# A change to a kernel

A Trainium2 kernel in raw Bass. Each change is traced through the code before it is run; then its result is given, and at the end why.

## The inputs

From the reference program:

~~~python
kernel_name = 'mk_hybrid_d1_jaxref_r8_f8b460'
~~~

The reference program's inputs, by name, type and shape:

~~~text
L0_attn_a_x: float32 [4, 1024, 128]
L0_attn_a_Wqkv: float32 [128, 384]
L0_attn_a_bqkv: float32 [384]
L0_attn_a_Wout: float32 [128, 128]
L0_attn_a_bout: float32 [128]
L0_attn_b_W_qkv: float32 [128, 384]
L0_attn_b_b_qkv: float32 [384]
L0_attn_b_W_out: float32 [128, 128]
L0_attn_b_b_out: float32 [128]
L0_ffn_w_gate: int32 [384, 128]
L0_ffn_w_up: int32 [384, 128]
L0_ffn_w_down: int32 [128, 384]
~~~

## The kernel

This version passes the check below. Parts that the changes do not touch are left out, as marked.

~~~python
# ... lines 1 to 3 stand in the diff
from concourse.alu_op_type import AluOpType as ALU
ACT = mybir.ActivationFunctionType
F32 = mybir.dt.float32
BF16 = mybir.dt.bfloat16
I32 = mybir.dt.int32
AX_X = mybir.AxisListType.X
P = 128
B, S, E, H = 4, 1024, 128, 16
HD = E // H
HIDDEN = 384
FB = HIDDEN // P
EPS = 1e-5
DEQUANT = 1.0 / 127.0
# ... lines 17 to 22 stand in the diff
CHUNKS = B * S // CHUNK
KB = S // P
HG = 4
GROUPS = H // HG
WINDOWS = B * GROUPS
PARTS = 3
PD = PARTS * HD
TERMS = PARTS * PD
SHIFT_ROW = 96
SHIFT_PARTS = 2
VH = HD + 1
VW = KB * HG * VH
VPAD = 32 - VH
BUFS = 3
RING = 3
# ... lines 38 to 44 stand in the diff
        for f in range(2):
            for j in range(KB):
                c0 = max(0, j * P - f * CHUNK) if causal else 0
                if c0 < CHUNK:
# ... lines 49 to 52 left out
        stream = []
        for f in range(2):
            for qb in range(TPC):
                for c in range(HG):
                    width = (TPC * f + qb + 1) * P if causal else S
                    for kh in range(2):
                        w = min(width - kh * CHUNK, CHUNK)
# ... lines 60 to 66 stand in the diff
        total_c, total_s = sum(x[4] for _, x in jobs), sum(slots)
        placed, k, done_c, done_s = [], 0, 0, 0
        for w in slots:
            done_s += w
            slot = []
# ... lines 72 to 79 left out
        for i, (dw, s) in enumerate(self.turn_steps):
            if (dw, s) == (0, self.half_end[0] + 2):
                self.turn_ends[i].append((0, "norm", 0))
            if (dw, s) == (1, 1):
                self.turn_ends[i].append((0, "norm", 1))
# ... lines 85 to 106 stand in the diff
    out_tiles = out.rearrange("b (t p) e -> p (b t) e", p=P)
    KPARTS = 2 * PARTS - 1
    STORES = (PARTS + KPARTS) * SEM_DMA
    LOADS = 3 * PARTS * SEM_DMA
    q_parts = nc.dram_tensor("q_parts", [WINDOWS, HG, PD, S], BF16, kind="Internal").ap()
    k_parts = nc.dram_tensor("k_parts", [WINDOWS, HG, KPARTS * HD, S], BF16, kind="Internal").ap()
    with ExitStack() as ctx:
        def sb(name, shape, dt):
            return ctx.enter_context(nc.sbuf_tensor(name, shape, dt))
        def sem(name):
            return ctx.enter_context(nc.semaphore(name))
        psum = ctx.enter_context(nc.psum_tensor("psum", [P, 8, CHUNK], F32))
# ... lines 119 to 122 left out
        xn = sb("xn", [P, 2, TPC, E], F32)
# ... lines 124 to 131 left out
        qop = sb("qop", [P, BUFS, 2, HG, CHUNK], BF16)
        kop = sb("kop", [P, BUFS, HG, S], BF16)
        probs = sb("probs", [P, PROBS, 2, CHUNK], F32)
# ... lines 135 to 137 left out
        zeros = sb("zeros", [P, HG * TPC], F32)
        shift = sb("shift", [P, 2, SHIFT_PARTS, HG * TPC], BF16)
# ... lines 140 to 147 left out
        wqkv = sb("wqkv", [P, 2, 3, E], F32)
        wout = sb("wout", [P, 2, E], F32)
        bias_row = sb("bias_row", [1, 2, 4, E], F32)
        bqk = sb("bqk", [P, 2, 2], F32)
        bvo = sb("bvo", [P, 2, 2, E], F32)
        early = probs[:].rearrange("p u h q -> p (u h q)")
        wsize = 3 * FB * P
        wint = early[:, 0:wsize].bitcast(I32).rearrange("p (k c d) -> p k c d", k=3, c=FB)
        wflt = early[:, wsize:2 * wsize].rearrange("p (k c d) -> p k c d", k=3, c=FB)
        wqkv_raw = early[:, 2 * wsize:2 * wsize + 6 * E].rearrange("p (l n) -> p l n", l=2)
        bias_raw = early[0:1, 2 * wsize + 6 * E:2 * wsize + 12 * E].rearrange("p (l n) -> p l n", l=2)
        wffn = sb("wffn", [P, 3, FB, P], F32)
        ident = sb("ident", [P, P], F32)
        ident_bf = sb("ident_bf", [P, P], BF16)
# ... lines 162 to 173 stand in the diff
        moment_steps = [sem(f"moment_steps{k}") for k in range(2)]
        var_ready = [sem(f"var_ready{k}") for k in range(2)]
        rstd_ready = [sem(f"rstd_ready{k}") for k in range(2)]
        xn_ready = [sem(f"xn_ready{k}") for k in range(2)]
        xt_psum = [sem(f"xt_psum{k}") for k in range(2)]
        xt_ready = [sem(f"xt_ready{k}") for k in range(2)]
# ... lines 180 to 184 left out
        v_ready = sem("v_ready")
        parts_stored = [sem(f"parts_stored{p}") for p in range(2)]
# ... lines 187 to 196 left out
        scores_ready = sem("scores_ready")
        probs_ready = sem("probs_ready")
        sums_done = sem("sums_done")
# ... lines 200 to 206 left out
        x_mid = sem("x_mid")
# ... lines 208 to 213 left out
        def wait(eng, s, value):
            if isinstance(value, int) and value <= 0:
                return
            eng.wait_ge(s, value)
# ... lines 218 to 222 left out
        def pipeline(eng, body, first=0):
# ... lines 224 to 228 left out
            for n in range(CHUNKS - 2, CHUNKS):
                body(n, n % 2, n)
        def stages(layer, m):
            return m + 2 < CHUNKS, 0 <= m + 1 < CHUNKS, m >= 0, m >= 0 and layer == 0
# ... lines 233 to 261 stand in the diff
                    rows = slice(s * PD, (s + 1) * PD)
                    for f in range(2):
                        src = q_parts[bass.ds(w, 1), :, :, f * CHUNK:(f + 1) * CHUNK]
                        sp.dma_start(qop[rows, buf, f], src.rearrange("o h r t -> r (o h) t")).then_inc(operands_loaded[buf], SEM_DMA)
# ... lines 266 to 286 stand in the diff
                        load_operands(w + 2, (buf + 2) % BUFS)
                    unit = unit_base + plan.units_before
                    for end in ends:
# ... lines 290 to 298 left out
            for c in range(CHUNKS):
                sp.wait_ge(x_new, CHUNKS + c + 1)
                sp.dma_start(out_tiles[:, c * TPC:(c + 1) * TPC, :], x[:, c * TPC:(c + 1) * TPC, :]).then_inc(stored, SEM_DMA)
# ... lines 302 to 321 stand in the diff
                nc.gpsimd.tensor_tensor(moments[:, at, 1], moments[:, at, 5], power[:], ALU.pow).then_inc(rstd_ready[k], 1)
            def third_part(g, buf):
# ... lines 324 to 332 stand in the diff
                third_part(n, buf)
            pipeline(pool, first_chunk)
            for layer, plan in enumerate(PLANS):
                pool.wait_ge(v_ready, (layer + 1) * CHUNKS)
                sums_base = layer * WINDOWS * PLANS[0].n
                half_base = layer * 2 * WINDOWS
                def copy_v(w, buf):
                    nc.gpsimd.tensor_copy(vwin[:, buf, :], v[:, bass.ds(w * VW, VW + VPAD)]).then_inc(vwin_ready, 1)
                def split_shift(w, f):
                    half = half_base + 2 * w + f
                    pool.wait_ge(negmax_ready, half + 1)
                    nc.gpsimd.tensor_tensor(shift[:, f, 0, :], negmax[:, f, :], zeros[:], ALU.add).then_inc(shift_begun, 1)
                    pool.wait_ge(shift_begun, half + 1)
# ... lines 346 to 353 stand in the diff
                    if copy:
                        pool.wait_ge(sums_done, sums_base + w * plan.n + 1)
                        copy_v(w + 2, (buf + 2) % BUFS)
# ... lines 357 to 361 left out
                for w in range(WINDOWS - 1 - BUFS, WINDOWS - 1):
                    turn(w, w % BUFS, plan.turn_ends, w + 2 < WINDOWS)
                turn(WINDOWS - 1, (WINDOWS - 1) % BUFS, plan.last_ends, False)
                pool.wait_ge(att_ready, half_base + 2 * WINDOWS + 2)
# ... lines 366 to 391 stand in the diff
                nc.scalar.copy(xt[:, buf, :], psum[:, bank, :]).then_inc(xt_ready[0], 1)
            def take_qk(layer, g, buf, banks):
                for t in range(2):
                    act.wait_ge(qkv_psum, 3 * g + t + 1)
                    if t == 0:
                        wait(act, rem_ready, g - 1)
                        wait(act, parts_stored[buf], (g - buf) * (STORES // 2))
                    src, bias = psum[:, banks + t, :], bqk[:, layer, t:t + 1]
                    nc.scalar.activation(qk[:, buf, t, :], src, ACT.Identity, bias=bias).then_inc(qk_ready, 1)
                    nc.scalar.activation(parts[:, buf, 0, t, :], src, ACT.Identity, bias=bias).then_inc(qk_ready, 1)
# ... lines 402 to 405 left out
                take_qk(0, n, buf, 2 + 3 * buf)
            pipeline(act, first_chunk)
            for layer, plan in enumerate(PLANS):
# ... lines 409 to 426 stand in the diff
                def copy_unit(w, kind, f, unit, static_unit):
                    bank = 2 * (static_unit % 2)
                    act.wait_ge(scores_ready, unit + 1)
                    if kind == "shift":
                        rows = SHIFT_PARTS * HG * TPC
                        nc.scalar.copy(shift_rows[:, f, :], psum[0:rows, bank, 0:P // 2].bitcast(BF16)).then_inc(probs_ready, 1)
                    else:
                        act.wait_ge(att_ready, half_base + 2 * w + f + 1)
                        src = psum[:, bank, :].rearrange("p (t h m) -> p t h m", t=TPC, h=HG)[:, :, :, 0:VH]
# ... lines 436 to 442 stand in the diff
                            copy_sums(w, 1)
                        unit, static_unit = unit + 2, static_unit + 2
                        for jw, kind, f in end:
# ... lines 446 to 458 stand in the diff
                unit += last * plan.units_turn
                unit, _ = turn(last, last_buf, plan.turn_steps[:plan.n - plan.turn], plan.last_ends, unit, unit)
                copy_sums(last, 1)
                copy_unit(last, "norm", 1, unit, unit)
                def silu(g, buf, c):
                    act.wait_ge(gate_up_psum, 2 * FB * g + 2 * c + 1)
                    if c == 0:
                        wait(act, down_psum, g)
                    nc.scalar.activation(hid[:, c, :], psum[:, 2 + 2 * (c % 2), :], ACT.Silu).then_inc(silu_ready, 1)
                def middle(n, buf, m):
# ... lines 469 to 482 left out
                    if out_stage:
                        act.wait_ge(xt_psum[1], g + 3)
                        wait(act, gate_up_psum, 2 * FB * (g + 2))
                        nc.scalar.copy(ffn_xt[:], psum[:, 0, :]).then_inc(xt_ready[1], 1)
                pipeline(act, middle, -2)
# ... lines 488 to 499 stand in the diff
                    col = bass.ds(n * TPC + t, 1)
                    ins = nc.vector.bn_stats(st[:, t, :], x[:, col, :].rearrange("p o e -> p (o e)"))
                ins.then_inc(moment_steps[k], 1)
# ... lines 503 to 514 left out
            def normalise(k, at, n, count, out, before):
                dve.wait_ge(rstd_ready[k], count + 1)
                wait(dve, xt_psum[k], before)
                for t in range(TPC):
                    col = bass.ds(n * TPC + t, 1)
                    ins = nc.vector.tensor_scalar(out[:, t, :], x[:, col, :].rearrange("p o e -> p (o e)"),
                                                  moments[:, at, 0, t:t + 1], moments[:, at, 1, t:t + 1], ALU.subtract, ALU.mult)
                ins.then_inc(xn_ready[k], 1)
# ... lines 523 to 526 left out
            def split_chunk(layer, n, buf, v_bank):
                g = layer * CHUNKS + n
                dve.wait_ge(qk_ready, 4 * (g + 1))
                wait(dve, part3_ready, g - 1)
                nc.vector.tensor_tensor(rem[:, buf], qk[:, buf], parts[:, buf, 0], ALU.subtract).then_inc(rem_ready, 1)
                dve.wait_ge(rem_ready, g + 1)
                wait(dve, parts_stored[buf], (g - buf) * (STORES // 2))
                nc.vector.tensor_copy(parts[:, buf, 1], rem[:, buf]).then_inc(part2_ready, 1)
                dve.wait_ge(qkv_psum, 3 * (g + 1))
                bv = bvo[:, layer, 0, :].rearrange("p (g c d) -> p g c d", g=GROUPS, d=HD)
                vb = v[:, bass.ds((n - buf) * (GROUPS * VW // 2), GROUPS * VW)].rearrange("p (g k c d) -> p g k c d", g=GROUPS, k=KB, d=VH)
                for t in range(TPC):
# ... lines 539 to 561 stand in the diff
                half_base = layer * 2 * WINDOWS
                def run_job(job, index, static_index):
                    f, c, qb, kh, width, diagonal = job
                    slot = static_index % RING
                    src, dst = psum[:, 4 + slot, 0:width], maxima[:, f, c, qb, kh:kh + 1]
                    dve.wait_ge(ring_full, index + 1)
                    if diagonal:
                        dve.sem_inc(begun, 1)
                        nc.vector.tensor_tensor_reduce(out=junk[:, slot, 0:width], in0=src, in1=mask[:, CHUNK - width:], scale=1.0,
                                                       scalar=LOWEST, op0=ALU.add, op1=ALU.max, accum_out=dst).then_inc(ring_free, 1)
                    else:
                        nc.vector.tensor_reduce(dst, src, AX_X, ALU.max).then_inc(ring_free, 1)
# ... lines 574 to 587 left out
                def turn(w, buf, jobs, ends, index, static_index, unit):
# ... lines 589 to 613 left out
                    for f, u in norms:
                        invert_denominators(w, f, u)
                        scales.append(f)
                    for f in scales:
                        scale_sums(w, f)
# ... lines 619 to 625 stand in the diff
                        negate_max(due, index - 1)
                    due = job[0] if plan.ends_half(job) else None
                if due is not None:
# ... lines 629 to 634 left out
                _, unit = turn(last, last % BUFS, plan.last_jobs, plan.last_ends, index, index, last * plan.units_turn + unit)
# ... lines 636 to 638 left out
                def middle(n, buf, m):
# ... lines 640 to 659 left out
                    if out_stage:
                        dve.wait_ge(oproj_psum, g + 3)
                        add_to_x(n + 2, 6, x_mid)
                        dve.wait_ge(x_mid, g + 3)
                        dve.sem_inc(begun, 1)
                        row_moments(1, 2, n + 2, g + 2)
                        normalise(1, 2, n + 2, g + 2, ffn_xn, g + 2)
# ... lines 667 to 692 stand in the diff
                return ins
            def transpose_xn(g, buf, bank):
                pe.wait_ge(xn_ready[0], g + 1)
                transpose_tiles(xn[:, buf], bank).then_inc(xt_psum[0], 1)
            def qkv_products(layer, g, buf, qk_banks, v_bank):
                pe.wait_ge(xt_ready[0], g + 1)
                for t in range(2):
                    mm(psum[:, qk_banks + t, :], wqkv[:, layer, t, :], xt[:, buf, :], start=True, stop=True).then_inc(qkv_psum, 1)
                for t in range(TPC):
                    ins = mm(psum[:, v_bank, t * P:(t + 1) * P], xt[:, buf, t * P:(t + 1) * P], wqkv[:, layer, 2, :],
                             start=True, stop=True)
                ins.then_inc(qkv_psum, 1)
            transpose_xn(0, 0, 0)
            def first_chunk(n, buf, m):
                if m + 1 < CHUNKS:
                    wait(pe, xt_ready[0], n)
                    transpose_xn(n + 1, 1 - buf, 1 - buf)
# ... lines 710 to 717 stand in the diff
                job_base = layer * PLANS[0].jobs_all
                unit_base = layer * PLANS[0].units_all
                sums_base = layer * WINDOWS * PLANS[0].n
                half_base = layer * 2 * WINDOWS
                def run_job(w, buf, job, index, static_index):
                    f, c, qb, kh, width, _ = job
                    slot = 4 + static_index % RING
                    wait(pe, ring_free, index - RING + 1)
                    if (f, c, qb, kh) == (0, 0, 0, 0):
                        earlier = layer * len(range(buf, WINDOWS, BUFS))
                        pe.wait_ge(operands_loaded[buf], (w - buf) * (LOADS // BUFS) + (earlier + 1) * LOADS)
                    mm(psum[:, slot, 0:width], qop[0:SHIFT_ROW, buf, f, c, qb * P:(qb + 1) * P], kop[0:SHIFT_ROW, buf, c, kh * CHUNK:kh * CHUNK + width],
                       start=True, stop=True).then_inc(ring_full, 1)
# ... lines 731 to 744 left out
                def transpose_unit(w, kind, f, unit, static_unit):
                    bank = 2 * (static_unit % 2)
                    half = half_base + 2 * w + f
                    wait(pe, probs_ready, unit - 1)
                    if kind == "shift":
                        pe.wait_ge(shift_ready, half + 1)
                        nc.tensor.transpose(psum[0:SHIFT_PARTS * HG * TPC, bank, 0:P // 2].bitcast(BF16),
                                            shift[:, f].rearrange("p k n -> p (k n)"), ident_bf[:]).then_inc(scores_ready, 1)
                    else:
                        pe.wait_ge(sums_ready, half + 1)
                        transpose_tiles(sums[:, f, :].rearrange("p (t q) -> p t q", t=TPC), bank).then_inc(scores_ready, 1)
                def weighted_sums(w, buf, s, unit):
                    f, j, c0 = plan.steps[s]
                    if s == 0:
                        pe.wait_ge(vwin_ready, layer * WINDOWS + w + 1)
                    if s == plan.half_start[f]:
                        wait(pe, sums_ready, half_base + 2 * w + f)
                    pe.wait_ge(probs_ready, unit + 2)
                    for c in range(HG):
                        slot = (buf * 2 * plan.n + 2 * s + c // 2) % PROBS
                        at = (j * HG + c) * VH
                        ins = mm(psum[32 * c:32 * c + 32, 7, c0:], vwin[:, buf, at:at + 32], probs[:, slot, c % 2, c0:],
                                 start=(j == 0), stop=(s == plan.half_end[f]), tile_position=(0, 32 * c))
                    ins.then_inc(sums_done, 1)
                def turn(w, buf, steps, jobs, ends, index, static_index, unit, static_unit):
                    prev = (0, plan.turn - 1, unit - 2)
                    for (dw, s), slots, end in zip(steps, jobs, ends):
                        for part in range(4):
                            for jw, job in slots[part]:
                                run_job(w + jw, (buf + jw) % BUFS, job, index, static_index)
                                index, static_index = index + 1, static_index + 1
# ... lines 776 to 780 left out
                        unit, static_unit = unit + 2, static_unit + 2
                        for jw, kind, f in end:
                            transpose_unit(w + jw, kind, f, unit, static_unit)
# ... lines 784 to 801 stand in the diff
                last, last_buf = WINDOWS - 1, (WINDOWS - 1) % BUFS
                index, unit = index + last * plan.jobs_turn, unit + last * plan.units_turn
                index, unit, prev = turn(last, last_buf, plan.turn_steps[:plan.n - plan.turn], plan.last_jobs, plan.last_ends,
# ... lines 805 to 808 left out
                pe.wait_ge(probs_ready, unit_base + plan.units_all)
                def middle(n, buf, m):
# ... lines 811 to 824 left out
                    if ffn_stage:
                        gate_up(0)
                        if layer == 0:
                            wait(pe, qk_ready, 4 * (g + CHUNKS))
                        gate_up(1)
                    if out_stage:
                        pe.wait_ge(ot_ready, g + 3)
                        wait(pe, xt_ready[1], g + 2)
                        transpose_tiles(ot, 0).then_inc(ot_psum, 1)
# ... lines 834 to 845 stand in the diff
                        ins.then_inc(oproj_psum, 1)
# ... lines 847 to 855 stand in the diff
                        down(range(TPC // 2))
                    if out_stage:
                        pe.wait_ge(xn_ready[1], g + 3)
                        transpose_tiles(ffn_xn, 0).then_inc(xt_psum[1], 1)
                    if ffn_stage:
                        down(range(TPC // 2, TPC)).then_inc(down_psum, 1)
                pipeline(pe, middle, -2)
                pe.wait_ge(x_new, (layer + 1) * CHUNKS)
# ... lines 864 to 866 left out
def kernel(**inputs):
# ... lines 868 to 872 left out
    for name in _INS:
        a = np.ascontiguousarray(inputs[name])
        arrays[f"in_{name}"] = a
        args.append(nc.dram_tensor(f"in_{name}", a.shape, mybir.dt.from_np(a.dtype), kind="ExternalInput").ap())
# ... lines 877 to 880 left out
~~~

## The check

Each version is built for the chip and then run in the instruction-level simulator with its race detector on. The run must end, and the outputs must be finite and agree with the reference within bounds. A version can fail by a data race, a semaphore race, a deadlock, NaN or inf, wrong values, a read of memory that it has not written, or a refusal by the build. The simulator fills memory that was never written with NaN and refuses most reads of bytes that still belong to an earlier tile.

## Change 1, to the kernel above

~~~diff
--- before.py
+++ after.py
@@ -1,3 +1,4 @@
+import struct
 from contextlib import ExitStack
 import concourse.bass as bass
 from concourse import mybir
@@ -17,6 +18,7 @@
 SCORE_SCALE = float(HD) ** -0.5
 MASKED = -1.0e30
 LOWEST = -3.0e38
+PAIR_OF_ONES = struct.unpack("<f", bytes.fromhex("803f803f"))[0]
 TILES = B * S // P
 CHUNK = 512
 TPC = CHUNK // P
@@ -38,7 +40,7 @@
 PROBS = 6
 SEM_DMA = 16
 class Plan:
-    def __init__(self, causal, turn, cut, idle_steps):
+    def __init__(self, causal, turn, cut, idle_steps, lead):
         self.causal = causal
         self.turn = turn
         self.steps = []
@@ -60,7 +62,6 @@
                         if w > 0:
                             stream.append((f, c, qb, kh, w, causal and kh * CHUNK + w == width))
         cut = len(stream) if cut is None else cut
-        self.before = [(0, x) for x in stream[:cut]]
         jobs = [(0, x) for x in stream[cut:]] + [(1, x) for x in stream[:cut]]
         self.turn_steps = [(0, s) for s in range(turn, n)] + [(1, s) for s in range(turn)]
         slots = [0 if i >= n - idle_steps else CHUNK - self.steps[s][2] for i, (_, s) in enumerate(self.turn_steps) for _ in range(4)]
@@ -85,22 +86,32 @@
             for jw, x in (y for slot in self.turn_jobs[i] for y in slot):
                 if self.ends_half(x):
                     self.turn_ends[i + 1].append((jw, "shift", x[0]))
-        ends = [k for k, (_, x) in enumerate(self.before) if self.ends_half(x)]
-        self.before_shifts = {min(k + 4, len(self.before) - 1): self.before[k][1][0] for k in ends}
+        units = [("exp", s, pair) for s in range(turn) for pair in range(2)]
+        events, due, start = [], {}, None
+        for k, x in enumerate(stream[:cut]):
+            events.append(("job", x))
+            if self.ends_half(x):
+                due[k + 4] = ("shift", x[0])
+                start = k + 4 + lead if x[0] == 0 else start
+            if k in due:
+                events.append(due.pop(k))
+            elif start is not None and k >= start and (k - start) % 3 == 0 and units:
+                events.append(units.pop(0))
+        self.before = events + units + list(due.values())
         own = [i for i, (dw, _) in enumerate(self.turn_steps) if dw == 0]
         self.last_jobs = [[[x for x in slot if x[0] == 0] for slot in self.turn_jobs[i]] for i in own]
         self.last_ends = [[x for x in self.turn_ends[i] if x[0] == 0] for i in own]
-        self.units_before = len(self.before_shifts) + 2 * turn
+        self.units_before = sum(kind != "job" for kind, *_ in self.before)
         self.units_turn = 2 * n + sum(map(len, self.turn_ends))
         self.units_all = (self.units_before + (WINDOWS - 1) * self.units_turn + 2 * len(own)
                           + sum(map(len, self.last_ends)) + 1)
-        self.jobs_before, self.jobs_turn = len(self.before), len(jobs)
+        self.jobs_before, self.jobs_turn = cut, len(jobs)
         self.jobs_all = WINDOWS * len(stream)
         assert self.units_turn % 2 == 0
     def ends_half(self, job):
         f, c, qb, kh, _, _ = job
         return (c, qb, kh) == (HG - 1, TPC - 1, 0 if self.causal and f == 0 else 1)
-PLANS = [Plan(causal=False, turn=3, cut=32 + 22, idle_steps=0), Plan(causal=True, turn=2, cut=None, idle_steps=1)]
+PLANS = [Plan(causal=False, turn=3, cut=32 + 22, idle_steps=0, lead=10), Plan(causal=True, turn=2, cut=None, idle_steps=1, lead=12)]
 def transformer_pair_kernel(nc, x_in, wqkv_a, bqkv_a, wout_a, bout_a, wqkv_b, bqkv_b, wout_b, bout_b,
                             w_gate, w_up, w_down, out):
     x_tiles = x_in.rearrange("b (t p) e -> p (b t) e", p=P)
@@ -162,12 +173,15 @@
         ones = sb("ones", [1, P], F32)
         mask = sb("mask", [P, CHUNK], F32)
         key_mask = sb("key_mask", [P, P], BF16)
-        x_loaded = sem("x_loaded")
-        weights_loaded = sem("weights_loaded")
+        x_loaded = [sem(f"x_loaded{k}") for k in range(3)]
+        qkv_weights_loaded = sem("qkv_weights_loaded")
+        other_weights_loaded = sem("other_weights_loaded")
         zeroed = sem("zeroed")
         consts_ready = sem("consts_ready")
+        v_set = sem("v_set")
         operands_zeroed = sem("operands_zeroed")
         ones_ready = sem("ones_ready")
+        wqkv_ready = sem("wqkv_ready")
         wflt_ready = sem("wflt_ready")
         setup_psum = sem("setup_psum")
         setup_ready = sem("setup_ready")
@@ -233,29 +247,34 @@
         block = ctx.enter_context(nc.Block())
         @block.sync
         def _(sp):
-            for c in range(CHUNKS):
-                sp.dma_start(x[:, c * TPC:(c + 1) * TPC, :], x_tiles[:, c * TPC:(c + 1) * TPC, :]).then_inc(x_loaded, SEM_DMA)
-            for l, (w, b, wo, bo) in enumerate(((wqkv_a, bqkv_a, wout_a, bout_a), (wqkv_b, bqkv_b, wout_b, bout_b))):
-                sp.dma_start(wqkv_raw[:, l, :], w).then_inc(weights_loaded, SEM_DMA)
-                sp.dma_start(wout[:, l, :], wo).then_inc(weights_loaded, SEM_DMA)
-                sp.dma_start(bias_raw[0:1, l, :], b.rearrange("(o n) -> o n", o=1)).then_inc(weights_loaded, SEM_DMA)
-                sp.dma_start(bias_row[0:1, l, 3, :], bo.rearrange("(o n) -> o n", o=1)).then_inc(weights_loaded, SEM_DMA)
+            def load_x(c, loaded):
+                sp.dma_start(x[:, c * TPC:(c + 1) * TPC, :], x_tiles[:, c * TPC:(c + 1) * TPC, :]).then_inc(loaded, SEM_DMA)
+            load_x(0, x_loaded[0])
+            for l, (w, b, bo) in enumerate(((wqkv_a, bqkv_a, bout_a), (wqkv_b, bqkv_b, bout_b))):
+                sp.dma_start(wqkv_raw[:, l, :], w).then_inc(qkv_weights_loaded, SEM_DMA)
+                sp.dma_start(bias_raw[0:1, l, :], b.rearrange("(o n) -> o n", o=1)).then_inc(qkv_weights_loaded, SEM_DMA)
+                sp.dma_start(bias_row[0:1, l, 3, :], bo.rearrange("(o n) -> o n", o=1)).then_inc(qkv_weights_loaded, SEM_DMA)
+            load_x(1, x_loaded[1])
+            for c in range(2, CHUNKS):
+                load_x(c, x_loaded[2])
             for k, w in enumerate((w_gate, w_up)):
-                sp.dma_start(wint[:, k], w.rearrange("(c p) d -> p c d", p=P)).then_inc(weights_loaded, SEM_DMA)
-            sp.dma_start(wint[:, 2], w_down.rearrange("d (c p) -> d c p", p=P)).then_inc(weights_loaded, SEM_DMA)
+                sp.dma_start(wint[:, k], w.rearrange("(c p) d -> p c d", p=P)).then_inc(other_weights_loaded, SEM_DMA)
+            sp.dma_start(wint[:, 2], w_down.rearrange("d (c p) -> d c p", p=P)).then_inc(other_weights_loaded, SEM_DMA)
+            for l, w in enumerate((wout_a, wout_b)):
+                sp.dma_start(wout[:, l, :], w).then_inc(other_weights_loaded, SEM_DMA)
             def store_parts(layer, i, half):
                 n = layer * CHUNKS + i * 2 + half
                 sp.wait_ge(qk_ready, 4 * (n + 1))
                 sp.wait_ge(part2_ready, n + 1)
                 sp.wait_ge(part3_ready, n + 1)
-                cols = slice(half * CHUNK, (half + 1) * CHUNK)
+                cols, sequence = slice(half * CHUNK, (half + 1) * CHUNK), bass.ds(i, 1)
                 q_dst = q_parts.rearrange("(b g) h (i d) t -> b i (g h) d t", g=GROUPS, d=HD)
                 k_dst = k_parts.rearrange("(b g) h (i d) t -> b i (g h) d t", g=GROUPS, d=HD)
                 for k in range(PARTS):
-                    sp.dma_start(q_dst[bass.ds(i, 1), k, :, :, cols].rearrange("o h d t -> (o h) d t"),
+                    sp.dma_start(q_dst[sequence, k, :, :, cols].rearrange("o h d t -> (o h) d t"),
                                  parts[:, half, k, 0, :]).then_inc(parts_stored[half], SEM_DMA)
                 for k in range(KPARTS):
-                    sp.dma_start(k_dst[bass.ds(i, 1), k, :, :, cols].rearrange("o h d t -> (o h) d t"),
+                    sp.dma_start(k_dst[sequence, k, :, :, cols].rearrange("o h d t -> (o h) d t"),
                                  parts[:, half, k % PARTS, 1, :]).then_inc(parts_stored[half], SEM_DMA)
             def load_operands(w, buf):
                 for s in range(PARTS):
@@ -266,21 +285,28 @@
                     src = k_parts[bass.ds(w, 1), :, s * HD:s * HD + PD, :]
                     sp.dma_start(kop[rows, buf], src.rearrange("o h r t -> r (o h) t")).then_inc(operands_loaded[buf], SEM_DMA)
             for layer, plan in enumerate(PLANS):
-                with sp.Fori(0, B) as i:
+                for half in range(2):
+                    store_parts(layer, 0, half)
+                for p in range(2):
+                    sp.wait_ge(parts_stored[p], (layer * B + 1) * STORES)
+                if layer == 0:
+                    sp.wait_ge(ones_ready, 1)
+                load_operands(0, 0)
+                load_operands(1, 1)
+                with sp.Fori(1, B) as i:
                     for half in range(2):
                         store_parts(layer, i, half)
                 for p in range(2):
-                    sp.wait_ge(parts_stored[p], (layer + 1) * CHUNKS // 2 * STORES)
-                unit_base = layer * PLANS[0].units_all
-                if layer == 0:
-                    sp.wait_ge(ones_ready, 3)
+                    sp.wait_ge(parts_stored[p], (layer + 1) * B * STORES)
+                unit = unit_base = layer * PLANS[0].units_all
                 def shift_to_operand(f, buf, unit):
                     sp.wait_ge(probs_ready, unit + 1)
                     sp.dma_start(qop[SHIFT_ROW:SHIFT_ROW + SHIFT_PARTS, buf, f], shift_rows[:, f, :]).then_inc(shift_loaded[f], SEM_DMA)
-                load_operands(0, 0)
-                load_operands(1, 1)
-                for k, f in enumerate(plan.before_shifts.values()):
-                    shift_to_operand(f, 0, unit_base + k)
+                for kind, *what in plan.before:
+                    if kind == "shift":
+                        shift_to_operand(what[0], 0, unit)
+                    if kind != "job":
+                        unit += 1
                 def turn(w, buf, ends, load):
                     if load:
                         sp.wait_ge(sums_done, layer * WINDOWS * PLANS[0].n + w * plan.n + 1)
@@ -302,20 +328,20 @@
             sp.wait_ge(stored, CHUNKS * SEM_DMA)
         @block.gpsimd
         def _(pool):
+            nc.gpsimd.memset(zeros[:], 0.0).then_inc(zeroed, 1)
             nc.gpsimd.memset(ident[:], 0.0).then_inc(zeroed, 1)
             nc.gpsimd.memset(mask[:], 0.0).then_inc(zeroed, 1)
             nc.gpsimd.memset(key_mask[:], 0.0).then_inc(zeroed, 1)
             nc.gpsimd.memset(ones[:], 1.0)
             nc.gpsimd.memset(power[:], -0.5)
-            nc.gpsimd.memset(zeros[:], 0.0)
-            pool.wait_ge(zeroed, 3)
+            pool.wait_ge(zeroed, 4)
             nc.gpsimd.affine_select(out=ident[:], in_=ident[:], compare_op=ALU.not_equal, fill=1.0, base=0,
                                     pattern=[[-1, P]], channel_multiplier=1).then_inc(zeroed, 1)
             nc.gpsimd.affine_select(out=mask[:, CHUNK - P:], in_=mask[:, CHUNK - P:], compare_op=ALU.is_ge, fill=MASKED, base=0,
                                     pattern=[[-1, P]], channel_multiplier=1)
             nc.gpsimd.affine_select(out=key_mask[:], in_=key_mask[:], compare_op=ALU.is_ge, fill=MASKED, base=0,
                                     pattern=[[1, P]], channel_multiplier=-1)
-            pool.wait_ge(zeroed, 4)
+            pool.wait_ge(zeroed, 5)
             nc.gpsimd.tensor_copy(ident_bf[:], ident[:]).then_inc(consts_ready, 1)
             def inverse_deviation(k, at, count):
                 pool.wait_ge(var_ready[k], count)
@@ -324,9 +350,14 @@
                 pool.wait_ge(part2_ready, g + 1)
                 wait(pool, parts_stored[buf], (g - buf) * (STORES // 2))
                 nc.gpsimd.tensor_tensor(parts[:, buf, 2], rem[:, buf], parts[:, buf, 1], ALU.subtract).then_inc(part3_ready, 1)
-            nc.gpsimd.memset(v[:], 1.0).then_inc(operands_zeroed, 1)
             inverse_deviation(0, 0, 1)
+            nc.gpsimd.memset(v[:], 1.0).then_inc(v_set, 1)
             inverse_deviation(0, 1, 2)
+            pool.wait_ge(operands_zeroed, 2)
+            pool.wait_ge(rstd_ready[0], 2)
+            nc.gpsimd.memset(kop[SHIFT_ROW:SHIFT_ROW + SHIFT_PARTS].rearrange("p u h t -> p (u h t)").bitcast(F32),
+                             PAIR_OF_ONES).then_inc(ones_ready, 1)
+            pool.wait_ge(ones_ready, 1)
             def first_chunk(n, buf, m):
                 if m + 2 < CHUNKS:
                     inverse_deviation(0, buf, n + 3)
@@ -346,8 +377,9 @@
                     nc.gpsimd.tensor_tensor(shift[:, f, 1, :], negmax[:, f, :], shift[:, f, 0, :], ALU.subtract).then_inc(shift_ready, 1)
                 copy_v(0, 0)
                 copy_v(1, 1)
-                for f in plan.before_shifts.values():
-                    split_shift(0, f)
+                for kind, *what in plan.before:
+                    if kind == "shift":
+                        split_shift(0, what[0])
                 pool.wait_ge(xn_ready[0], (layer + 1) * CHUNKS)
                 nc.gpsimd.tensor_tensor(x[:], x[:], bvo[:, layer, 1:2, :].broadcast_to([P, TILES, E]), ALU.add).then_inc(x_biased, 1)
                 def turn(w, buf, ends, copy):
@@ -366,26 +398,27 @@
                 def middle(n, buf, m):
                     out_stage, _, _, qkv_stage = stages(layer, m)
                     g = layer * CHUNKS + n
-                    if qkv_stage:
-                        inverse_deviation(0, buf, g + CHUNKS + 1)
                     if out_stage:
                         wait(pool, ot_psum, g + 2)
                         windows_of = bass.ds((n + 2 - buf) * (GROUPS // 2), GROUPS) if not isinstance(n, int) else \
                             slice((n + 2) // 2 * GROUPS, ((n + 2) // 2 + 1) * GROUPS)
                         src = att[:, windows_of, TPC * buf:TPC * (buf + 1), :].rearrange("p g t e -> p t g e")
                         nc.gpsimd.tensor_copy(ot[:].rearrange("p t (g e) -> p t g e", g=GROUPS), src).then_inc(ot_ready, 1)
+                    if qkv_stage:
+                        inverse_deviation(0, buf, g + CHUNKS + 1)
+                    if out_stage:
                         inverse_deviation(1, 2, g + 3)
                     if qkv_stage:
                         third_part(g + CHUNKS, buf)
                 pipeline(pool, middle, -2)
         @block.scalar
         def _(act):
+            act.wait_ge(zeroed, 1)
+            for tile in (qop[64:P].rearrange("p u f h t -> p (u f h t)"), kop[64:P].rearrange("p u h t -> p (u h t)")):
+                nc.scalar.copy(tile.bitcast(F32), zeros[64:P, 0:1].broadcast_to([P - 64, BUFS * HG * S // 2])).then_inc(operands_zeroed, 1)
             act.wait_ge(setup_psum, 1)
-            nc.scalar.copy(bqk[:].rearrange("p l t -> p (l t)"), psum[:, 0, 0:4])
-            nc.scalar.copy(bvo[:].rearrange("p l t e -> p (l t e)"), psum[:, 1, :]).then_inc(setup_ready, 1)
-            for k in range(3):
-                act.wait_ge(setup_psum, 2 + k)
-                nc.scalar.copy(wffn[:, k].rearrange("p c d -> p (c d)"), psum[:, 2 + k, 0:HIDDEN]).then_inc(setup_ready, 1)
+            nc.scalar.copy(bqk[:].rearrange("p l t -> p (l t)"), psum[:, 6, 0:4])
+            nc.scalar.copy(bvo[:].rearrange("p l t e -> p (l t e)"), psum[:, 7, :]).then_inc(setup_ready, 1)
             def copy_xt(g, buf, bank):
                 act.wait_ge(xt_psum[0], g + 1)
                 wait(act, qkv_psum, 3 * (g - 1))
@@ -409,18 +442,17 @@
                 unit_base = layer * PLANS[0].units_all
                 sums_base = layer * WINDOWS * PLANS[0].n
                 half_base = layer * 2 * WINDOWS
-                def exp_units(w, wmod, s, unit, static_unit):
+                def exp_unit(w, wmod, s, pair, unit, static_unit):
                     f, j, c0 = plan.steps[s]
-                    for pair in range(2):
-                        bank = 2 * ((static_unit + pair) % 2)
-                        slot = (wmod * 2 * plan.n + 2 * s + pair) % PROBS
-                        act.wait_ge(scores_ready, unit + pair + 1)
-                        if pair == 0:
-                            before = w * plan.n + s + 1 - PROBS // 2
-                            if not (isinstance(before, int) and before <= 0):
-                                act.wait_ge(sums_done, sums_base + before)
-                        nc.scalar.activation(probs[:, slot, :, c0:], psum[:, bank:bank + 2, c0:], ACT.Exp,
-                                             scale=SCORE_SCALE).then_inc(probs_ready, 1)
+                    bank = 2 * (static_unit % 2)
+                    slot = (wmod * 2 * plan.n + 2 * s + pair) % PROBS
+                    act.wait_ge(scores_ready, unit + 1)
+                    if pair == 0:
+                        before = w * plan.n + s + 1 - PROBS // 2
+                        if not (isinstance(before, int) and before <= 0):
+                            act.wait_ge(sums_done, sums_base + before)
+                    nc.scalar.activation(probs[:, slot, :, c0:], psum[:, bank:bank + 2, c0:], ACT.Exp,
+                                         scale=SCORE_SCALE).then_inc(probs_ready, 1)
                 def copy_sums(w, f):
                     act.wait_ge(sums_done, sums_base + w * plan.n + plan.half_end[f] + 1)
                     nc.scalar.copy(sums[:, f, :], psum[:, 7, :]).then_inc(sums_ready, 1)
@@ -436,7 +468,8 @@
                         nc.scalar.copy(att_raw[:, f], src).then_inc(probs_ready, 1)
                 def turn(w, buf, steps, ends, unit, static_unit):
                     for (dw, s), end in zip(steps, ends):
-                        exp_units(w + dw, (buf + dw) % BUFS, s, unit, static_unit)
+                        for pair in range(2):
+                            exp_unit(w + dw, (buf + dw) % BUFS, s, pair, unit + pair, static_unit + pair)
                         if s == plan.half_start[1]:
                             copy_sums(w + dw, 0)
                         if dw == 1 and s == 0:
@@ -446,13 +479,18 @@
                             copy_unit(w + jw, kind, f, unit, static_unit)
                             unit, static_unit = unit + 1, static_unit + 1
                     return unit, static_unit
+                if layer == 0:
+                    for k in range(3):
+                        act.wait_ge(setup_psum, 2 + k)
+                        nc.scalar.copy(wffn[:, k].rearrange("p c d -> p (c d)"), psum[:, k, 0:HIDDEN]).then_inc(setup_ready, 1)
                 unit = unit_base
-                for f in plan.before_shifts.values():
-                    copy_unit(0, "shift", f, unit, unit)
-                    unit += 1
-                for s in range(plan.turn):
-                    exp_units(0, 0, s, unit, unit)
-                    unit += 2
+                for kind, *what in plan.before:
+                    if kind == "shift":
+                        copy_unit(0, "shift", what[0], unit, unit)
+                    elif kind == "exp":
+                        exp_unit(0, 0, what[0], what[1], unit, unit)
+                    if kind != "job":
+                        unit += 1
                 windows(act, lambda w, buf: turn(w, buf, plan.turn_steps, plan.turn_ends, w * plan.units_turn + unit,
                                                  buf * plan.units_turn + unit), WINDOWS - 1)
                 last, last_buf = WINDOWS - 1, (WINDOWS - 1) % BUFS
@@ -488,12 +526,6 @@
         @block.vector
         def _(dve):
             dve.sem_inc(att_ready, 2)
-            dve.wait_ge(weights_loaded, 11 * SEM_DMA)
-            for l in range(2):
-                for dst, src in ((wqkv[:, l], wqkv_raw[:, l]), (bias_row[0:1, l, 0:3], bias_raw[:, l])):
-                    nc.vector.tensor_copy(dst.rearrange("p t (h d) -> p t h d", d=HD),
-                                          src.rearrange("p (h t d) -> p t h d", t=3, d=HD))
-            nc.vector.tensor_scalar(wflt, wint, DEQUANT, None, ALU.mult).then_inc(wflt_ready, 1)
             def row_moments(k, at, n, count):
                 st, mo = stats[:, at], moments[:, at]
                 for t in range(TPC):
@@ -539,23 +571,31 @@
                     src = psum[:, v_bank, t * P:(t + 1) * P].rearrange("p (g c d) -> p g c d", g=GROUPS, d=HD)
                     ins = nc.vector.tensor_tensor(vb[:, :, TPC * buf + t, :, 0:HD], src, bv, ALU.add)
                 ins.then_inc(v_ready, 1)
-            dve.wait_ge(x_loaded, CHUNKS * SEM_DMA)
-            for n in range(2):
-                row_moments(0, n, n, n)
-                normalise(0, n, n, n, xn[:, n], 0)
-            dve.wait_ge(setup_ready, 4)
-            dve.wait_ge(operands_zeroed, 1)
+            def order_columns(l):
+                for dst, src in ((wqkv[:, l], wqkv_raw[:, l]), (bias_row[0:1, l, 0:3], bias_raw[:, l])):
+                    ins = nc.vector.tensor_copy(dst.rearrange("p t (h d) -> p t h d", d=HD),
+                                                src.rearrange("p (h t d) -> p t h d", t=3, d=HD))
+                ins.then_inc(wqkv_ready, 1)
+            dve.wait_ge(x_loaded[0], SEM_DMA)
+            row_moments(0, 0, 0, 0)
+            dve.wait_ge(qkv_weights_loaded, 6 * SEM_DMA)
+            order_columns(0)
+            normalise(0, 0, 0, 0, xn[:, 0], 0)
+            order_columns(1)
+            dve.wait_ge(x_loaded[1], SEM_DMA)
+            row_moments(0, 1, 1, 1)
+            normalise(0, 1, 1, 1, xn[:, 1], 0)
+            dve.wait_ge(x_loaded[2], (CHUNKS - 2) * SEM_DMA)
+            dve.wait_ge(setup_ready, 1)
+            dve.wait_ge(v_set, 1)
             def first_chunk(n, buf, m):
                 if m + 2 < CHUNKS:
                     row_moments(0, buf, n + 2, n + 2)
+                    normalise(0, buf, n + 2, n + 2, xn[:, buf], n + 1)
                 split_chunk(0, n, buf, 4 + 3 * buf)
-                if m + 2 < CHUNKS:
-                    normalise(0, buf, n + 2, n + 2, xn[:, buf], n + 1)
             pipeline(dve, first_chunk)
-            nc.vector.memset(qop[64:P], 0.0).then_inc(ones_ready, 1)
-            nc.vector.memset(kop[64:P], 0.0).then_inc(ones_ready, 1)
-            dve.wait_ge(ones_ready, 2)
-            nc.vector.memset(kop[SHIFT_ROW:SHIFT_ROW + SHIFT_PARTS], 1.0).then_inc(ones_ready, 1)
+            dve.wait_ge(other_weights_loaded, 5 * SEM_DMA)
+            nc.vector.tensor_scalar(wflt, wint, DEQUANT, None, ALU.mult).then_inc(wflt_ready, 1)
             for layer, plan in enumerate(PLANS):
                 job_base = layer * PLANS[0].jobs_all
                 unit_base = layer * PLANS[0].units_all
@@ -619,7 +659,9 @@
                     return index, unit
                 index = job_base
                 due = None
-                for dw, job in plan.before:
+                for kind, job, *_ in plan.before:
+                    if kind != "job":
+                        continue
                     run_job(job, index, index)
                     index += 1
                     if due is not None:
@@ -667,26 +709,20 @@
                     if qkv_stage:
                         if m == 0:
                             dve.wait_ge(vwin_ready, WINDOWS)
-                        split_chunk(1, n, buf, 6)
+                        split_chunk(1, n, buf, 1)
                 pipeline(dve, middle, -2)
         @block.tensor
         def _(pe):
             mm = nc.tensor.matmul
-            pe.wait_ge(weights_loaded, 11 * SEM_DMA)
-            pe.wait_ge(wflt_ready, 1)
             pe.wait_ge(consts_ready, 1)
+            pe.wait_ge(wqkv_ready, 2)
             for l in range(2):
                 for t in range(2):
-                    mm(psum[:, 0, 2 * l + t:2 * l + t + 1], bias_row[0:1, l, t, :], ones[0:1, 0:1], start=True, stop=True)
+                    mm(psum[:, 6, 2 * l + t:2 * l + t + 1], bias_row[0:1, l, t, :], ones[0:1, 0:1], start=True, stop=True)
             for l in range(2):
-                mm(psum[:, 1, 2 * l * E:2 * l * E + E], ones[0:1, :], bias_row[0:1, l, 2, :], start=True, stop=True)
-                ins = mm(psum[:, 1, 2 * l * E + E:2 * l * E + 2 * E], ones[0:1, :], bias_row[0:1, l, 3, :], start=True, stop=True)
+                mm(psum[:, 7, 2 * l * E:2 * l * E + E], ones[0:1, :], bias_row[0:1, l, 2, :], start=True, stop=True)
+                ins = mm(psum[:, 7, 2 * l * E + E:2 * l * E + 2 * E], ones[0:1, :], bias_row[0:1, l, 3, :], start=True, stop=True)
             ins.then_inc(setup_psum, 1)
-            for k in range(3):
-                for c in range(FB):
-                    ins = nc.tensor.transpose(psum[:, 2 + k, c * P:(c + 1) * P], wflt[:, k, c, :], ident[:])
-                ins.then_inc(setup_psum, 1)
-            pe.wait_ge(setup_ready, 4)
             def transpose_tiles(src, bank):
                 for t in range(TPC):
                     ins = nc.tensor.transpose(psum[:, bank, t * P:(t + 1) * P], src[:, t, :], ident[:])
@@ -710,8 +746,12 @@
                 wait(pe, qk_ready, 4 * (n - 1))
                 wait(pe, v_ready, n - 1)
                 qkv_products(0, n, buf, 2 + 3 * buf, 4 + 3 * buf)
+            pe.wait_ge(setup_ready, 1)
             pipeline(pe, first_chunk)
-            pe.wait_ge(ones_ready, 3)
+            def transpose_weights(k):
+                for c in range(FB):
+                    ins = nc.tensor.transpose(psum[:, k, c * P:(c + 1) * P], wflt[:, k, c, :], ident[:])
+                ins.then_inc(setup_psum, 1)
             for layer, plan in enumerate(PLANS):
                 pe.wait_ge(qk_ready, 4 * (layer + 1) * CHUNKS)
                 pe.wait_ge(v_ready, (layer + 1) * CHUNKS)
@@ -784,18 +824,24 @@
                             unit, static_unit = unit + 1, static_unit + 1
                     return index, unit, prev
                 index, unit = job_base, unit_base
-                for k, (dw, job) in enumerate(plan.before):
-                    run_job(0, 0, job, index, index)
-                    index += 1
-                    if k in plan.before_shifts:
-                        transpose_unit(0, "shift", plan.before_shifts[k], unit, unit)
-                        unit += 1
-                for s in range(plan.turn):
-                    scores(0, 0, s, 0, unit, unit)
-                    scores(0, 0, s, 1, unit + 1, unit + 1)
-                    if s:
-                        weighted_sums(0, 0, s - 1, unit - 2)
-                    unit += 2
+                for kind, *what in plan.before:
+                    if kind == "job":
+                        run_job(0, 0, what[0], index, index)
+                        index += 1
+                        if layer == 0 and index in (4, 8, 12):
+                            pe.wait_ge(wflt_ready, 1)
+                            transpose_weights(index // 4 - 1)
+                        continue
+                    if layer == 0 and unit == 0:
+                        pe.wait_ge(setup_ready, 4)
+                    if kind == "shift":
+                        transpose_unit(0, "shift", what[0], unit, unit)
+                    else:
+                        s, pair = what
+                        scores(0, 0, s, pair, unit, unit)
+                        if s and pair:
+                            weighted_sums(0, 0, s - 1, unit - 3)
+                    unit += 1
                 windows(pe, lambda w, buf: turn(w, buf, plan.turn_steps, plan.turn_jobs, plan.turn_ends,
                                                 w * plan.jobs_turn + index, buf * plan.jobs_turn + index,
                                                 w * plan.units_turn + unit, buf * plan.units_turn + unit), WINDOWS - 1)
@@ -834,12 +880,10 @@
                     if ffn_stage:
                         gate_up(2)
                     if qkv_stage:
-                        wait(pe, xt_ready[0], g + CHUNKS)
+                        wait(pe, v_ready, g + CHUNKS)
                         transpose_xn(g + CHUNKS, buf, 1)
                     if out_stage:
                         pe.wait_ge(ot_t_ready, g + 3)
-                        if layer == 0:
-                            wait(pe, v_ready, g + CHUNKS)
                         wait(pe, x_mid, g + 2)
                         for t in range(TPC):
                             ins = mm(psum[:, 6, t * P:(t + 1) * P], ot_t[:, t * P:(t + 1) * P], wout[:, layer, :], start=True, stop=True)
@@ -847,9 +891,7 @@
                     if qkv_stage:
                         if ffn_stage:
                             pe.wait_ge(hid_ready, FB * (g + 1) + 2)
-                        if out_stage:
-                            pe.wait_ge(x_mid, g + 3)
-                        qkv_products(1, g + CHUNKS, buf, 4, 6)
+                        qkv_products(1, g + CHUNKS, buf, 4, 1)
                     if ffn_stage:
                         pe.wait_ge(hid_ready, FB * (g + 2))
                         wait(pe, x_new, g + 1)
~~~

### Trace

1. Hunks in order.
- `struct` and `PAIR_OF_ONES` are added.
- `Plan` takes `lead`; `before` becomes a list of job, shift and exp events.
- `x_loaded` splits in three and the weights semaphore in two. `v_set` and `wqkv_ready` are new.
- SP reorders its loads. Operand windows 0 and 1 load after sequence 0 is stored.
- Pool sets `zeros` first and writes the ones rows of `kop`. In `middle`, the layer-1 rstd moves behind the `ot` copy.
- ACT zeroes `qop`/`kop` rows 64 up. Setup biases move to banks 6 and 7, and the `wffn` copies go to the attention start, banks 0 to 2.
- DVE reorders its setup and moves `normalise` ahead of `split_chunk`; `wflt` comes later.
- PE transposes weights between jobs 4, 8 and 12. Layer-1 V moves from bank 6 to bank 1, and three waits change.

2. Plan, layer 0. The stream has 64 jobs and the cut is 54. `ends_half` is true at k=31, so the shift falls at 35 and `start` is 45. Exps go at 45, 48 and 51, and three more follow the jobs. Units: shift 0, exps 1 to 6, `units_before` 7, as before (1+6).
Layer 1 has 16+32=48 jobs. The first end is k=15, the shift 19, start 31; exps go at 31, 34, 37, 40. The second end, k=47, leaves `due[51]`, appended last. Units: shift 0, exps 1 to 4, shift 5, total 6, the old 2+4. Tuple unpacking fits: `("job", x)` gives `what[0]`, `("exp", s, pair)` gives two.

3. Does PE's `prev = (0, plan.turn - 1, unit - 2)` still name the right unit in layer 1? The last exp units are base+3 and base+4, while prev says base+4. `weighted_sums` then waits `probs_ready` base+6, one more than needed. Unit base+5 is the shift copy, whose transpose PE has already issued and which needs no weighted sum. It is an over-wait only. Inside `before`, pair 1 of step s passes `unit - 3`, the first unit of s-1 since the exps are consecutive; it waits `unit - 1`, which covers both.

4. Could the early exps starve? At k=45 scores for f=0 need the f=0 shift: DVE has run job 32 for `negate_max`, Pool splits, PE transposes at 35, ACT copies, SP transfers. No member waits on later jobs. In layer 1 steps 0 and 1 belong to f=0, so the late f=1 shift is not needed by them. The body of `scores` is left out. Slots 2s+pair stay within 0..5, and `before` is at most 0.

5. Aliasing in `probs`: `wint` is 0..1151, `wflt` 1152..2303, `wqkv_raw` 2304..3071, `bias_raw` 3072..3839, all within 6144. The first exp writes slot 0. ACT has first waited `setup_psum` 4, after all weight transposes, which follow `wflt_ready`, which follows the read of `wint`. `wqkv_raw` is consumed before `wqkv_ready` 2, on which PE's first product rests. Ordered.

6. Weight transposes use banks 0, 1, 2, last read by ACT's xt and qk copies; PE waits `qk_ready` 32 at the layer start. Jobs use banks 4 to 6. Unit 0 waits `setup_ready` 4 (one bias, three `wffn`). DVE scales `wflt` before its jobs, so job 4 finds ring slots and `wflt_ready` without a cycle.

7. Load counts: `x_loaded` 1, 1, 6 DMAs, waits 16, 16, 96; `qkv_weights_loaded` 6, wait 96; other 3+2=5, wait 80. Each is a full total, so partial engine increments cannot satisfy it early. `wout` reaches PE through DVE's wait and `wflt_ready`; `bias_row` part 3 through `wqkv_ready`.

8. Early operand loads. One `store_parts` adds 8×16=128=`STORES` to its half. The wait `(layer * B + 1) * STORES` is exact, with nothing later issued. Windows 0 and 1 lie in sequence 0. The remaining stores go to other windows. In layer 1, are `qop` buffers free? The first stores wait `qk_ready` 36, produced after PE's layer-0 attention, so those reads are over.

9. Zeroing. `qop[64:P]` holds 3·2·4·512=12288 bf16, or 6144 fp32; `kop` likewise; the source broadcast is `BUFS * HG * S // 2`=6144. `zeros` is Pool's first increment, so `zeroed` ≥1 suffices on a FIFO engine. Ident's wait rises to 4 and the later one to 5. Pool waits `operands_zeroed` 2 before its memset. Bytes 80 3f 80 3f make two bf16 1.0 values. SP waits `ones_ready` before loading rows 0..71. PE drops its own wait, but its `operands_loaded` wait comes from DMAs issued after SP's.

10. Start-up cycle? DVE's moments 0 lead Pool's rstd 1; then columns and normalise 0 run, `wqkv_ready` 2, and PE does the biases. Pool sets `v` and takes moments 1. ACT's zeroing needs only `zeroed`. Is ACT's own `bqk` write finished before it serves as a bias pointer? `take_qk` waits `qkv_psum`, and those products follow PE's `setup_ready` wait. Closed.

11. `first_chunk` on DVE: `normalise` for n+2 waits rstd n+3, Pool's first act in its body, and `xt_psum` n+1. At n=0, PE already did `transpose_xn(0, 0, 0)`. At n=3, PE transposes chunk 3 in body 2, after body 1's waits on chunk 0. At n=6 the branch is off. No cycle.

12. Bank 1 in `middle`. `transpose_xn` waits `v_ready` g+8, the DVE read of the previous V: g=0 needs 8, g=3 needs 11, g=7 needs 15. Products overwrite the transpose after `xt_ready[0]` g+9. The removed `xt_ready` wait is implied by V being finished. The removed `x_mid` g+3 and `v_ready` waits guarded the sharing of bank 6, now only oproj, still under `x_mid` g+2. The destination of `down` is left out, but bank 1 already took xn transposes there.

13. Pool's reorder: rstd for layer 1 now waits `ot_psum` g+2, supplied by PE's previous body near its start. DVE's V split ends its previous body and needs the previous PE products. Both rstd calls keep their relative order.

14. No fault is found. The riskiest access is layer-1 V in bank 1, closed by `wait(pe, v_ready, g + CHUNKS)` and by the `xt_ready[0]` wait in `qkv_products`. The remaining doubt is in the omitted lines. The forecast is that the version passes.

Verdict before the run: it passes the check (chance of passing: 86 in 100).

### Result

The version passed the check.

## Why change 1 passed

A near version failed with a data race:

~~~text
RaceCondition: Single-core race (core 0)
WRITE(zeros) without proper synchronization with prior op READ(zeros) which is Activation instruction #2, but this WRITE is only synchronized with Activation instructions through #0.
Prior Instruction I-1248 : ACT TensorCopy out=[dt.float32@kop_set+393216:[[6144, 64], [1, 6144]]] in=[dt.float32@zeros_set+1024:[[16, 64], [0, 6144]]]  update:S[operands_zeroed]++1
Current Instruction I-760 :  PL Memset out=[dt.float32@zeros_set:[[16, 128], [1, 16]]] mode=Const constant=0 
~~~

From that version to this one:

~~~diff
--- before.py
+++ after.py
@@ -329,4 +329,5 @@
         @block.gpsimd
         def _(pool):
+            nc.gpsimd.memset(zeros[:], 0.0).then_inc(zeroed, 1)
             nc.gpsimd.memset(ident[:], 0.0).then_inc(zeroed, 1)
             nc.gpsimd.memset(mask[:], 0.0).then_inc(zeroed, 1)
@@ -334,6 +335,5 @@
             nc.gpsimd.memset(ones[:], 1.0)
             nc.gpsimd.memset(power[:], -0.5)
-            nc.gpsimd.memset(zeros[:], 0.0)
-            pool.wait_ge(zeroed, 3)
+            pool.wait_ge(zeroed, 4)
             nc.gpsimd.affine_select(out=ident[:], in_=ident[:], compare_op=ALU.not_equal, fill=1.0, base=0,
                                     pattern=[[-1, P]], channel_multiplier=1).then_inc(zeroed, 1)
@@ -342,5 +342,5 @@
             nc.gpsimd.affine_select(out=key_mask[:], in_=key_mask[:], compare_op=ALU.is_ge, fill=MASKED, base=0,
                                     pattern=[[1, P]], channel_multiplier=-1)
-            pool.wait_ge(zeroed, 4)
+            pool.wait_ge(zeroed, 5)
             nc.gpsimd.tensor_copy(ident_bf[:], ident[:]).then_inc(consts_ready, 1)
             def inverse_deviation(k, at, count):
@@ -355,6 +355,8 @@
             inverse_deviation(0, 1, 2)
             pool.wait_ge(operands_zeroed, 2)
+            pool.wait_ge(rstd_ready[0], 2)
             nc.gpsimd.memset(kop[SHIFT_ROW:SHIFT_ROW + SHIFT_PARTS].rearrange("p u h t -> p (u h t)").bitcast(F32),
                              PAIR_OF_ONES).then_inc(ones_ready, 1)
+            pool.wait_ge(ones_ready, 1)
             def first_chunk(n, buf, m):
                 if m + 2 < CHUNKS:
~~~

The easiest place to break is the new zeroing on ACT. It reads `zeros[64:P, 0:1]` behind `act.wait_ge(zeroed, 1)`, so the first increment of `zeroed` must stand for `zeros`. The line `nc.gpsimd.memset(zeros[:], 0.0).then_inc(zeroed, 1)`, first on Pool, makes it so. Each core runs its share in order, and an instruction completes only when all eight have finished. The `ident` memset therefore cannot raise the count first.

In the near version the `zeros` memset came after `power` and raised nothing. The wait could be met by the memset of `ident`. The message shows I-1248, the ACT copy from `zeros_set` into `kop_set`, as the prior READ, and Pool's memset I-760 as the WRITE with no order between them. The rule comes from the message: a write needs a synchronization path from another engine's earlier read of the same bytes. Here the intended order is the reverse, write then read, and the code's count supplies it.

The extra increment is matched by `pool.wait_ge(zeroed, 4)` and `pool.wait_ge(zeroed, 5)`: four memsets, then the `ident` select. Left at 3 and 4, either could pass one memset or select too early (not run).

On a chip. No chip run of this version is shown, and a pass in the simulator leaves that open.

The trace in hindsight. Step 9 decided it: "`zeros` is Pool's first increment", with the thresholds 4 and 5 recounted correctly. Step 14 ranks layer-1 V in bank 1 as riskiest instead.

Step 11's "after body 1's waits on chunk 0" holds only for `xt_ready[0]`, where body 1 waits for 1. Its `qk_ready` and `v_ready` counts are `4 * (1 - 1)` = 0 and `1 - 1` = 0, which ask for nothing. Body 2 is the first to wait on those two for chunk 0, after its transpose of chunk 3; the absence of a cycle stands.

Step 9 passes over `pool.wait_ge(rstd_ready[0], 2)` and `pool.wait_ge(ones_ready, 1)`; no printed message shows what their absence would do.

Steps 4 and 12 leaned on left-out `scores` and `down`. The pass settles those doubts for the simulator only.

To carry over. When a new reader on another engine waits for a count on a shared semaphore, check which instruction's increment meets that count and whether the buffer's own write raises it. Then recount every other wait on that semaphore.
